# A change to a kernel

A Trainium2 kernel in raw Bass. Each change is traced through the code before it is run; then its result is given, and at the end why.

## The inputs

From the reference program:

~~~python
kernel_name = 'mk_adaln_ffn_d1_seqx_r2_6d2b80'
~~~

The reference program's inputs, by name, type and shape:

~~~text
x: float32 [4, 1024, 1024]
cond_2048: float32 [4, 1024]
L0_cond_W_ih: float32 [1024, 3072]
L0_cond_W_hh: float32 [1024, 3072]
L0_cond_b_ih: float32 [3072]
L0_cond_b_hh: float32 [3072]
L0_ffn_ln_gamma: float32 [1024]
L0_ffn_ln_beta: float32 [1024]
L0_ffn_spline_bases: float32 [64, 16, 16]
L0_ffn_spline_slopes: float32 [64, 16, 16]
L0_ffn_output_scale: float32 [64]
~~~

## The kernel

This version passes the check below. Parts that the changes do not touch are left out, as marked.

~~~python
import concourse.bass as bass
from concourse import mybir
from contextlib import ExitStack
F32 = mybir.dt.float32
F16 = mybir.dt.float16
BF16 = mybir.dt.bfloat16
I32 = mybir.dt.int32
ALU = mybir.AluOpType
ACT = mybir.ActivationFunctionType
AX = mybir.AxisListType
BATCH, SEQ, D = 4, 1024, 1024
P = 128
KB = D // P
CHUNKS = 16
LEN = SEQ // CHUNKS
TOKENS = BATCH * SEQ
SETS = 2
COLS = CHUNKS // SETS * BATCH
QUARTERS = P // COLS
QF = D // QUARTERS
# ... lines 21 to 26 stand in the diff
WARM = WARM_HEADS + WARM_FULL
# ... lines 28 to 33 stand in the diff
DIFF_TILE = DIFF_FROM // 2
EARLY = DIFF_TILE - 4
ENDS_TILES = ((0, EARLY), (EARLY, TILES - 2), (TILES - 2, TILES))
ENDS_STEPS = 15
ENDS_MOST = max(b - a for a, b in ENDS_TILES)
NT = 64
SLICE = D // NT
# ... lines 41 to 46 stand in the diff
BW = TOKENS // NBLK
TB = BW // P
CW = 512
CBLOCKS = 3 * D // CW
# ... lines 51 to 55 left out
def input_product(nc, ctx, t, W_ih, W_hh, b_ih, b_hh, xT, gi_dram, slopes, gamma, beta, gamma_t, beta_t,
                  out_scale, sign_dram, x_rows, hs_dram):
    def sb(name, shape, dt=F32):
        return ctx.enter_context(nc.sbuf_tensor(name, shape, dt))
    def sem(name):
        return ctx.enter_context(nc.semaphore(name))
    w_hi, w_lo = t["w_hi"], t["w_lo"]
# ... lines 63 to 83 left out
    rows_begun = sem("rows_begun")
# ... lines 85 to 88 left out
    with nc.Block() as block:
        @block.sync
        def _(sp):
# ... lines 92 to 94 left out
                    sp.wait_ge(w_lo_ready, j - 1)
                sp.dma_start(wstage[:, j % 2], w_piece(src.rearrange("(k p) n -> p k n", p=P), m)).then_inc(w_loaded[j % 2], 16)
            def load_x(n, k):
# ... lines 98 to 105 stand in the diff
            load_x(0, 2 * KX)
            load_x(0, 3 * KX)
            load_w(2, W_ih, 2)
            load_w(3, W_ih, 3)
            sp.dma_start(bias_row[:].rearrange("p q f -> p (q f)"), b_ih.broadcast_to([P, 3 * D])).then_inc(bias_loaded, 16)
            for q in range(QUARTERS):
                sp.dma_start(bias_h[:, q], b_hh[:, q * QW:q * QW + RZ].broadcast_to([P, RZ])).then_inc(bias_loaded, 16)
            for m in range(4, PIECES):
                load_w(m, W_ih, m)
            for q in range(QUARTERS):
                sp.dma_start(t["bias_hn"][q * COLS:(q + 1) * COLS, :],
                             b_hh[:, q * QW + RZ:(q + 1) * QW].broadcast_to([COLS, QF])).then_inc(rows_loaded, 16)
            sp.dma_start(slope_rows[:].rearrange("t j g -> t (j g)"), slopes[:]).then_inc(slopes_loaded, 16)
            sp.dma_start(t["gamma_s"][:], gamma.broadcast_to([P, D])).then_inc(rows_loaded, 16)
            sp.dma_start(t["beta_s"][:], beta.broadcast_to([P, D])).then_inc(rows_loaded, 16)
# ... lines 121 to 125 left out
            sp.sem_inc(wait_carrier, 1)
# ... lines 127 to 134 left out
            with sp.Fori(1, NBLK - 1) as n:
                sp.wait_ge(x_hi_ready, n * XPARTS + XPARTS)
                sp.sem_inc(wait_carrier, 1)
                sp.wait_ge(x_lo_ready, n * XPARTS + XPARTS)
                sp.sem_inc(wait_carrier, 1)
# ... lines 140 to 145 left out
            sp.wait_ge(rows_begun, (NBLK - 1) * 16)
        def split_w_hi(act, j, m):
            act.wait_ge(w_loaded[j % 2], 16 * (j // 2 + 1))
            nc.scalar.activation(w_piece(w_hi, m), wstage[:, j % 2], ACT.Copy, scale=W_SCALE).then_inc(w_hi_ready, 1)
        def split_x_hi(act, n, buf, k):
            act.wait_ge(x_loaded[k // KX], n * 16 + 16)
            nc.scalar.activation(x_hi[:, buf, k:k + KX], xstage[:, k:k + KX], ACT.Copy, scale=S_SCALE).then_inc(x_hi_ready, 1)
        def store_gi(act, n, e):
            cb, tb = divmod(e, TB)
            act.wait_ge(acc_free, n * ACCS + (BANKS + e + 1))
            act.dma_start(gi_dram[bass.ds(n * BW + tb * P, P), cb * CW:(cb + 1) * CW], out_stage[:, tb]).then_inc(gi_stored[tb], 16)
        @block.scalar
        def _(act):
# ... lines 159 to 170 left out
            with act.Fori(1, NBLK - 1, 2) as n:
                for u in range(2):
                    for e in range(ACCS):
                        if e == 8:
                            act.wait_ge(acc_ready, (n + u) * ACCS)
                            act.sem_inc(wait_carrier, 1)
# ... lines 177 to 204 left out
        def _(dve):
# ... lines 206 to 223 left out
            nc.vector.tensor_tensor(t["beta_s"][:], t["beta_s"][:], sign_b[:], ALU.mult).then_inc(rows_ready, 1)
# ... lines 225 to 240 left out
        def _(pe):
            def products(u, e, ks):
                cb, tb = divmod(e, TB)
                for k in ks:
                    hi, lo = x_hi[:, u, k, tb * P:(tb + 1) * P], x_lo[:, u, k, tb * P:(tb + 1) * P]
# ... lines 246 to 250 left out
            def whole(n, u, e):
                pe.wait_ge(acc_free, n * ACCS + (e + 1))
                products(u, e, range(KB)).then_inc(acc_ready, 1)
# ... lines 254 to 282 left out
def recurrence(nc, ctx, t, h0, gi_dram, sums_dram, states_dram, hs_dram, x_rows, y_rows, tables):
    def sb(name, shape, dt=F32):
        return ctx.enter_context(nc.sbuf_tensor(name, shape, dt))
    def pb(name, shape, dt=F32):
        return ctx.enter_context(nc.psum_tensor(name, shape, dt))
    def sem(name):
        return ctx.enter_context(nc.semaphore(name))
    def set_sems(name):
        return [sem(f"{name}_{'ab'[s]}") for s in range(SETS)]
    def slot_sems(name):
        return [[sem(f"{name}_{'ab'[s]}{u}") for u in range(2)] for s in range(SETS)]
# ... lines 294 to 302 stand in the diff
    not_z = sb("not_z", [P, SETS, QF])
    rn = sb("rn", [P, SETS, QF])
    n_sum = sb("n_sum", [P, SETS, QF])
    n_act = sb("n_act", [P, SETS, QF])
    z_old = sb("z_old", [P, SETS, QF])
# ... lines 308 to 317 left out
    h_tok = sb("h_tok", [P, D])
# ... lines 319 to 335 left out
    row_now = sb("row_now", [P, 1], I32)
    affine_left = sb("affine_left", [NT, 2, 2 * SLICE])
# ... lines 338 to 344 stand in the diff
    rz_bank = [pb(f"rz_bank{s}", [P, 512]) for s in range(SETS)]
    n_bank = [pb(f"n_bank{s}", [P, 512]) for s in range(SETS)]
# ... lines 347 to 361 stand in the diff
                         "pass_judged", "first_judged"))
    y_begun, y_added, h_tok_loaded, sum_ready, mean_ready, square_ready, var_ready, rstd_ready, shift_ready = (
        sem(n) for n in ("y_begun", "y_added", "h_tok_loaded", "sum_ready", "mean_ready", "square_ready", "var_ready",
# ... lines 365 to 372 left out
    FULL, HEADS, KEPT, DIFFS, LAST = range(5)
    def pair_of(p, i):
        return p * TILES + i + WARM // 2
    def steps_to(it, u):
        return it * 2 + (u + 1)
    def from_diffs(it):
# ... lines 379 to 384 stand in the diff
        body(0, True)
        eng.wait_ge(pass_judged, 1)
        eng.sem_inc(wait_carrier, 1)
        with eng.If(eng.value_load(flag[0:1, 0:1], min_val=0, max_val=P) > 0):
            with eng.Fori(1, CHUNKS + 1) as p:
                with eng.If(eng.value_load(flag[0:1, 0:1], min_val=0, max_val=P) > 0):
                    body(p, False)
                    eng.wait_ge(pass_judged, p + 1)
                    eng.sem_inc(wait_carrier, 1)
    with nc.Block() as block:
        def pe_products(s, w, state, first, closing):
            for bank, a, b in ((rz_bank[s], 0, RZ), (n_bank[s], RZ, QW)):
                for j in range(JB):
                    for q in range(QUARTERS):
                        last = nc.tensor.matmul(bank[q * COLS:(q + 1) * COLS, 0:b - a], state[:, s, j], w[:, j, q * QW + a:q * QW + b],
                                                start=first and j == 0, stop=closing and j == JB - 1, skip_group_check=True)
                if closing:
                    last.then_inc((rz_done if a == 0 else n_done)[s], 1)
# ... lines 403 to 408 stand in the diff
                    pe_products(s, w_lo, hi, False, False)
# ... lines 410 to 416 stand in the diff
                if after[s]:
                    after[s]()
        def pe_turn(pe, T):
            pe.wait_ge(hit_ready, T)
            pe.sem_inc(wait_carrier, 1)
            nc.tensor.transpose(hit_bank[0:NT, 0:P], hit[:], t["ident"][:]).then_inc(hit_turned, 1)
        def pe_affine(pe, p, batch):
            a, b = ENDS_TILES[batch]
            pe.wait_ge(hit_t_ready, p * TILES + b)
            pe.sem_inc(wait_carrier, 1)
# ... lines 427 to 431 left out
        def _(pe):
            pe.sem_inc(hit_turned, 1)
# ... lines 434 to 439 left out
            def one_pass(p, first):
# ... lines 441 to 462 left out
                nc.tensor.matmul(misc_bank[:, 64:65], t["ones"][:], gap_over[:], start=True, stop=True)\
                  .then_inc(gap_summed, 1)
                pe_turn(pe, T)
                pe_affine(pe, p, 2)
# ... lines 467 to 475 stand in the diff
            nc.scalar.activation(n_act[:, s], n_sum[:, s], ACT.Tanh).then_inc(n_ready[s], 1)
            if after_tanh:
                after_tanh()
# ... lines 479 to 484 stand in the diff
            nc.scalar.activation(state_out[:, s], flat(h_turned[:, s]), ACT.Copy, scale=S_SCALE).then_inc(state_out_ready[s], 1)
        def act_diff(act, it, u, s):
            act.wait_ge(hi_ready[s], steps_to(it, u) + 2)
            nc.scalar.activation(rz[:, s, 0:QF], flat(hi[:, s]), ACT.Square,
                                 accum_out=diff_norm2[:, s, bass.ds(from_diffs(it) + (u + 1), 1)]).then_inc(diff_seen[s], 1)
        def act_sum(act, T):
            act.wait_ge(h_tok_loaded, T * 16)
            nc.scalar.activation(xhat[:], h_tok[:], ACT.Copy, accum_out=row_sum[:]).then_inc(sum_ready, 1)
        def act_squares(act, T):
            act.wait_ge(sum_ready, T)
            nc.scalar.activation(neg_mean[:], row_sum[:], ACT.Copy, scale=-1.0 / D).then_inc(mean_ready, 1)
            act.wait_ge(mean_ready, T)
            nc.scalar.activation(xhat[:], h_tok[:], ACT.Square, bias=neg_mean[:], accum_out=square_sum[:]).then_inc(square_ready, 1)
# ... lines 498 to 509 left out
        def _(act):
            for s in range(SETS):
                act.sem_inc(hi_ready[s], 1)
            with act.Fori(0, WARM_HEADS // 2) as it:
                for u in range(2):
                    for s in range(SETS):
                        act_step(act, it, u, s, 0, HEADS)
            for s in range(SETS):
                act_keep(act, WARM_HEADS // 2 - 1, 1, s)
# ... lines 519 to 525 stand in the diff
                for s in range(SETS):
                    act.wait_ge(turned[s], steps_to(pair_of(p, -1), 1) + turns)
                    nc.scalar.activation(hi[:, s], h_turned[:, s], ACT.Copy, scale=S_SCALE).then_inc(hi_ready[s], 1)
# ... lines 529 to 531 left out
                def tile(i, modes, routed):
# ... lines 533 to 542 left out
                    act_step(act, it, 1, 1, turns, modes[1], after_gates=(lambda: act_hit(act, T - 1, i - 2)) if routed else None,
                             after_tanh=lambda: act_normalise(act, T, i - 1))
# ... lines 545 to 560 left out
                act_hit(act, T, TILES - 1)
            passes(act, one_pass)
# ... lines 563 to 595 stand in the diff
                dve.wait_ge(state_out_ready[s], it * 2 + (u + 1 - WARM_HEADS))
            nc.vector.transpose(flat(h_turned[:, s]), h_new).then_inc(turned[s], 1)
            if mode in (DIFFS, LAST):
                dve.wait_ge(turned[s], n + (seeds - 1))
                dve.wait_ge(warm_state_loaded[s][u], from_diffs(it) * 8 + 16 * (1 + u))
                if mode == DIFFS:
                    dve.wait_ge(diff_seen[s], from_diffs(it) + (u + 1))
                nc.vector.scalar_tensor_tensor(out=flat(hi[:, s]), in0=flat(h_turned[:, s]), scalar=S_SCALE, in1=warm_state[:, s, u],
# ... lines 604 to 609 stand in the diff
                                           op0=ALU.mult, op1=ALU.subtract).then_inc(lo_ready[s], 1)
        def dve_signed(dve, T):
            dve.wait_ge(xhat_ready, T)
            nc.vector.tensor_tensor(signed[:], xhat[:], t["gamma_s"][:], ALU.mult).then_inc(scaled_ready, 1)
            dve.wait_ge(scaled_ready, T)
            nc.vector.tensor_tensor(signed[:], signed[:], t["beta_s"][:], ALU.add).then_inc(signed_ready, 1)
        def dve_route(dve, T):
# ... lines 617 to 636 left out
            nc.vector.scalar_tensor_tensor(out=hit_ids[:], in0=keys[:], scalar=best[:], in1=t["tile_ids"][:],
                                           op0=ALU.is_equal, op1=ALU.mult, accum_out=tile_id[:]).then_inc(tile_id_ready, 1)
        def dve_ends(dve, p, batch, part):
# ... lines 640 to 647 left out
            def of_experts(ap):
                return ap.rearrange("p (i o) -> p i o", o=1).broadcast_to([P, n, NT])
            scaled, records = normal[:, 0:n], t["records"][:, a:b]
            low, high = tok_ends[:, 0, 0:n], tok_ends[:, 1, 0:n]
            hit_ends, by_expert = ends_hit[:, 0:n], ends_hit[:, 0:n].rearrange("p i t -> p t i")
# ... lines 653 to 658 stand in the diff
                dve.sem_inc(wait_carrier, 1)
                step(3, nc.vector.tensor_tensor(scaled, scaled, affine[:, a:b, 0:SLICE], ALU.mult))
                step(4, nc.vector.tensor_tensor(records, scaled, affine[:, a:b, SLICE:2 * SLICE], ALU.add))
# ... lines 662 to 671 left out
            else:
                step(13, nc.vector.tensor_tensor(hit_ends, hit_ends, miss[:, 0:n], ALU.subtract))
                step(14, nc.vector.tensor_reduce(batch_ends[:, 1], by_expert, AX.X, ALU.max))
                step(15, nc.vector.tensor_tensor(t["ends"][:, 1], batch_ends[:, 1], t["ends"][:, 1] if batch else batch_ends[:, 1], ALU.max))
        @block.vector
# ... lines 677 to 683 stand in the diff
                        dve_step(dve, it, u, s, 1, HEADS)
            for s in range(SETS):
                dve_low(dve, s, WARM_HEADS + 1)
                dve.sem_inc(lo_ready[s], WARM_HEADS)
# ... lines 688 to 692 left out
            def begin(p, first):
                last = steps_to(pair_of(p, -1), 1)
                for s in range(SETS):
# ... lines 696 to 704 stand in the diff
                    dve.wait_ge(start_shifted, 64)
                for s in range(SETS):
# ... lines 707 to 712 left out
            def one_pass(p, first):
# ... lines 714 to 734 left out
                if first:
                    tile(DIFF_TILE - 2, (FULL, FULL), True, 0)
                    tile(DIFF_TILE - 1, (FULL, LAST), True, 2)
                    with dve.Fori(DIFF_TILE, TILES) as i:
# ... lines 739 to 744 stand in the diff
                    dve.wait_ge(h_ready[s], last)
                nc.vector.tensor_copy(next_start[:, 1], h[:, 0, 1]).then_inc(start_step, 1)
                dve_route(dve, T - 1)
                if not first:
# ... lines 749 to 753 left out
                nc.vector.tensor_tensor(gap_all[:], next_start[:], h_start[:], ALU.subtract).then_inc(gap_step, 1)
# ... lines 755 to 757 left out
                if first:
                    for s in range(SETS):
                        dve.wait_ge(diff_seen[s], WARM_FULL + 1)
                    nc.vector.tensor_scalar(gap_beyond[:], gap[:], TOLERANCE, None, ALU.is_gt).then_inc(first_judged, 1)
                    nc.vector.tensor_tensor(diff_both[:], diff_norm2[:, 0], diff_norm2[:, 1], ALU.add).then_inc(first_judged, 1)
# ... lines 763 to 779 left out
        def pool_scale(pool, T, tile):
            pool.wait_ge(square_ready, T)
            pool.sem_inc(wait_carrier, 1)
            nc.gpsimd.tensor_scalar(var_eps[:], square_sum[:], 1.0 / D, LN_EPS, ALU.mult, ALU.add).then_inc(var_ready, 1)
            pool.wait_ge(var_ready, T)
            nc.gpsimd.tensor_tensor(rstd[:, one(tile)], var_eps[:], t["neg_half"][:], ALU.pow).then_inc(rstd_ready, 1)
            pool.wait_ge(rstd_ready, T)
            nc.gpsimd.tensor_tensor(shift[:, one(tile)], neg_mean[:], rstd[:, one(tile)], ALU.mult).then_inc(shift_ready, 1)
        def pool_add(pool, T, tile):
# ... lines 789 to 795 stand in the diff
            pool.wait_ge(row_known, T * 2 - 1)
            pool.sem_inc(wait_carrier, 1)
            nc.gpsimd.tensor_copy(row_now[:], row_f[:]).then_inc(row_known, 1)
            nc.gpsimd.tensor_copy(t["row_i"][:, one(tile)], row_f[:])
            nc.gpsimd.tensor_copy(hits[:, one(tile)].rearrange("p o t -> p (o t)"), hit[:]).then_inc(hit_kept, 1)
            pool.wait_ge(row_known, T * 2)
# ... lines 802 to 808 stand in the diff
            pool.sem_inc(wait_carrier, 1)
            nc.gpsimd.tensor_copy(t["picks"][:, one(tile)].rearrange("p o j -> p (o j)"), pick_now[:]).then_inc(pick_kept, 1)
        @block.gpsimd
# ... lines 812 to 822 stand in the diff
                ins.then_inc(split_step, 1)
                pool.wait_ge(split_step, done[0])
# ... lines 825 to 847 left out
            passes(pool, one_pass)
        def gi_rows(pos, s, q, a, b):
# ... lines 850 to 873 stand in the diff
        def store_h(sp, it, tile, s, u):
# ... lines 875 to 893 stand in the diff
            for q in range(QUARTERS):
# ... lines 895 to 902 stand in the diff
                sp.sem_inc(sums_stored[s], 16)
                sp.sem_inc(state_stored[s], 16)
# ... lines 905 to 907 left out
            sp.dma_start(curves, tables[:]).then_inc(curves_loaded, 16)
            for q in range(QUARTERS):
                sp.dma_start(next_start[q * COLS:q * COLS + BATCH, 0], h0[q]).then_inc(h0_loaded, 16)
# ... lines 911 to 915 left out
            for s in range(SETS):
                store_state(sp, WARM_HEADS // 2 - 1, s, 1)
            with sp.Fori(WARM_HEADS // 2, WARM // 2 - 1) as it:
# ... lines 919 to 925 stand in the diff
                for u in range(2):
# ... lines 927 to 933 stand in the diff
                if first:
                    shift_starts(sp, WARM // 2 - 1)
                begin_y(sp, 0)
                if first:
                    for s in range(SETS):
                        sp.wait_ge(sums_stored[s], (WARM_FULL + 1) * 16)
                        sp.wait_ge(state_stored[s], (WARM_FULL + 2) * 16)
                    for s in range(SETS):
                        load_state(sp, DIFF_FROM - 1, s, 1)
                def steps(i, after):
# ... lines 944 to 952 left out
                def next_diffs(i):
                    def load(s, u):
                        load_sums(sp, i * 2 + (2 + u), s, u)
                        sp.wait_ge(hi_ready[s], steps_to(pair_of(0, i), u) + 2)
                        sp.sem_inc(wait_carrier, 1)
                        load_state(sp, i * 2 + (2 + u), s, u)
                    return load
                def rows(i, load):
# ... lines 961 to 975 left out
                sp.wait_ge(y_added, p * (TILES * 16) + TILES * 16)
                sp.sem_inc(wait_carrier, 1)
            passes(sp, one_pass)
def spline(nc, ctx, t, y_slices):
    def sb(name, shape, dt=F32):
        return ctx.enter_context(nc.sbuf_tensor(name, shape, dt))
    def sem(name):
        return ctx.enter_context(nc.semaphore(name))
    rows, hits_t, curve_parts, row_i, records = t["rows"], t["hits_t"], t["curve_parts"], t["row_i"], t["records"]
# ... lines 985 to 1005 left out
    GROUPS, at = [], 0
    while at < TILES:
        GROUPS.append((at, min(at + (3 if len(GROUPS) % 2 else 4), TILES)))
        at = GROUPS[-1][1]
# ... lines 1010 to 1016 left out
    def curves_of(g):
        a, b = GROUPS[g]
        first = 4 * (g % 2)
        return curve_bank[:, first:first + b - a].rearrange("p i (j c g) -> p (i j) c g", c=2, g=GRID)
    with nc.Block() as block:
# ... lines 1022 to 1049 left out
        def _(dve):
# ... lines 1051 to 1058 left out
            split_exactly(nc.vector, dve, [row_parts[:, i] for i in range(3)], [row_left[:, i] for i in range(2)],
                          rows[:, ROW_SCALE:ROW], step).then_inc(rows_split, 1)
            def wide(ap):
                return ap.rearrange("p (i o) -> p i o", o=1).broadcast_to([P, ap.shape[1], SLICE])
            def cells(n):
                a, b = CELLS[n]
                s = slice(a, b)
                scale, tile_id, low, high = (per_tok[:, s, f] for f in range(4))
# ... lines 1067 to 1086 left out
            def choose(g):
# ... lines 1088 to 1095 left out
                base, slope = (curve[:, :, c, 0].rearrange("p (i j) -> p i j", j=SLICE) for c in range(2))
                step(nc.vector.tensor_tensor(rise[:, s], slope, local[:, s], ALU.mult))
                nc.vector.tensor_tensor(value[:, s], base, rise[:, s], ALU.add).then_inc(curve_used, 1)
                dve.wait_ge(curve_used, g + 1)
                nc.vector.tensor_tensor(delta[:, s], value[:, s], wide(per_tok[:, s, 0]), ALU.mult).then_inc(delta_ready, 1)
# ... lines 1101 to 1106 left out
        def _(pool):
            for g, (a, b) in enumerate(GROUPS):
                pool.wait_ge(delta_ready, g + 1)
                for i in range(a, b):
                    pool.indirect_dma_start(out=y_slices[:], out_offset=bass.IndirectOffsetOnAxis(ap=row_i[:, i:i + 1], axis=0),
                                            in_=delta[:, i], in_offset=None, compute_op=ALU.add).then_inc(added, 16)
            pool.wait_ge(added, 16 * TILES)
def constants(nc, t):
    made = t["const_made"]
    with nc.Block() as block:
        @block.gpsimd
        def _(pool):
            nc.gpsimd.memset(t["ident"][:], 0.0).then_inc(made, 1)
# ... lines 1120 to 1140 stand in the diff
            "w_hi": ([P, KB, 3 * D], F16), "w_lo": ([P, KB, 3 * D], F16),
# ... lines 1142 to 1148 stand in the diff
        t = {n: ctx.enter_context(nc.sbuf_tensor(n, s, d)) for n, (s, d) in shapes.items()}
        t["const_made"] = ctx.enter_context(nc.semaphore("const_made"))
        constants(nc, t)
        with ExitStack() as phase:
# ... lines 1153 to 1157 left out
        t["row_i"] = ctx.enter_context(nc.sbuf_tensor("row_i", [P, TILES], I32))
        t["affine_parts"] = ctx.enter_context(nc.sbuf_tensor("affine_parts", [NT, 3, 2 * SLICE], BF16))
        t["hits"] = ctx.enter_context(nc.sbuf_tensor("hits", [P, TILES, NT], BF16))
        t["records"] = ctx.enter_context(nc.sbuf_tensor("records", [P, TILES, SLICE], F32))
        t["ends"] = ctx.enter_context(nc.sbuf_tensor("ends", [P, 2, NT], F32))
        t["hits_t"] = ctx.enter_context(nc.sbuf_tensor("hits_t", [NT, TILES, P], BF16))
# ... lines 1164 to 1172 stand in the diff
    import concourse.bacc as bacc
    from concourse.bass_utils import run_bass_kernel_spmd
    def lay(a):
        return np.ascontiguousarray(a)
    def by_quarter(a):
        a = np.asarray(a)
        return a.reshape(-1, 3, QUARTERS, QF).transpose(0, 2, 1, 3).reshape(-1, 3 * D)
    x = np.asarray(x)
    steps = x.reshape(BATCH, CHUNKS // SETS, SETS, TILES, 2, D)
# ... lines 1182 to 1188 stand in the diff
        "gamma": lay(np.asarray(L0_ffn_ln_gamma).reshape(1, D)), "beta": lay(np.asarray(L0_ffn_ln_beta).reshape(1, D)),
        "gamma_t": lay(np.asarray(L0_ffn_ln_gamma).reshape(NT, SLICE)),
        "beta_t": lay(np.asarray(L0_ffn_ln_beta).reshape(NT, SLICE)),
        "slopes": lay(np.asarray(L0_ffn_spline_slopes).reshape(NT, SLICE * GRID)),
        "tables": lay(np.stack([np.asarray(L0_ffn_spline_bases).reshape(NT, SLICE, GRID),
                                np.asarray(L0_ffn_spline_slopes).reshape(NT, SLICE, GRID)], axis=2).reshape(NT, -1)),
        "out_scale": lay(np.asarray(L0_ffn_output_scale).reshape(NT, 1)),
# ... lines 1196 to 1203 stand in the diff
~~~

## The check

Each version is built for the chip and then run in the instruction-level simulator with its race detector on. The run must end, and the outputs must be finite and agree with the reference within bounds. A version can fail by a data race, a semaphore race, a deadlock, NaN or inf, wrong values, a read of memory that it has not written, or a refusal by the build. The simulator fills memory that was never written with NaN and refuses most reads of bytes that still belong to an earlier tile.

## Change 1, to the kernel above

~~~diff
--- before.py
+++ after.py
@@ -21,6 +21,7 @@
 JB = QF // COLS
 QW = 3 * QF
 RZ = 2 * QF
+RECORD = QW + QF
 POS = SETS * COLS
 WARM_HEADS = 24
 WARM_FULL = 20
@@ -28,6 +29,7 @@
 TILES = LEN // 2
 W_SCALE, S_SCALE = 1024.0, 256.0
 UNSCALE = 1.0 / (W_SCALE * S_SCALE)
+SUM_SCALE = 16.0
 TOLERANCE = 2.0 ** -20
 DIFF_BOUND = 2.0 ** -8
 DIFF_FROM = LEN - WARM_FULL
@@ -41,6 +43,7 @@
 GRID = 16
 PER_CLUSTER = 8
 CLUSTERS = NT // PER_CLUSTER
+QSLICES = QF // SLICE
 LN_EPS = 1e-5
 BIG = 1e30
 NBLK = 8
@@ -98,8 +101,8 @@
                 sp.dma_start(xstage[:, k:k + KX], xT.rearrange("(k p) n -> p k n", p=P)[:, k:k + KX, bass.ds(n * BW, BW)])\
                   .then_inc(x_loaded[k // KX], 16)
             def begin_rows(i, count):
-                sp.dma_start(hs_dram[bass.ds(i, count)].rearrange("i p f -> (i p) f"),
-                             x_rows[bass.ds(i, count)].rearrange("i p f -> (i p) f")).then_inc(rows_begun, 16)
+                sp.dma_start(hs_dram[bass.ds(i, count)].rearrange("i q p f -> (i q p) f"),
+                             x_rows[bass.ds(i, count)].rearrange("i q p f -> (i q p) f")).then_inc(rows_begun, 16)
             for j in range(2):
                 load_w(j, W_ih, j)
                 load_x(0, j * KX)
@@ -294,9 +297,10 @@
     w_hi, w_lo, h, hi, flag = t["w_hi"], t["w_lo"], t["h"], t["hi"], t["flag"]
     lo = sb("lo", [P, SETS, JB, COLS], F16)
     h_turned = sb("h_turned", [P, SETS, JB, COLS])
-    gi = sb("gi", [P, SETS, 2, QW])
-    gi_n = sb("gi_n", [P, SETS, 2, QF])
+    gi = sb("gi", [P, SETS, 2, RECORD])
     sums = sb("sums", [P, SETS, QW])
+    saved = sb("saved", [P, SETS, 2, QW], F16)
+    saved_in = [[gi[:, s, u, 0:QW].bitcast(F16).rearrange("p (a f) -> p a f", a=2) for u in range(2)] for s in range(SETS)]
     warm_state = sb("warm_state", [P, SETS, 2, QF])
     state_out = warm_state[:, :, 0]
     rz = sb("rz", [P, SETS, RZ])
@@ -338,7 +342,7 @@
     normal = sb("normal", [P, ENDS_MOST, SLICE])
     tok_ends = sb("tok_ends", [P, 2, ENDS_MOST])
     miss = sb("miss", [P, ENDS_MOST, NT])
-    ends_hit = sb("ends_hit", [P, ENDS_MOST, NT])
+    ends_hit = saved[:].rearrange("p s a f -> p (s a f)").bitcast(F32)[:, 0:ENDS_MOST * NT].rearrange("p (i t) -> p i t", t=NT)
     batch_ends = sb("batch_ends", [P, 2, NT])
     curves, *curves_left = (a[0:NT, 0:2 * SLICE * GRID] for a in (xhat, signed, h_tok))
     rstd, shift, hits, hits_t = t["rstd"], t["shift"], t["hits"], t["hits_t"]
@@ -347,15 +351,15 @@
     hit_bank = pb("hit_bank", [P, 512])
     misc_bank = pb("misc_bank", [P, 512])
     affine = pb("affine", [P, TILES, 2 * SLICE])
-    gi_loaded, gi_n_loaded, warm_state_loaded, h_stored = (
-        slot_sems(n) for n in ("gi_loaded", "gi_n_loaded", "warm_state_loaded", "h_stored"))
+    gi_loaded, warm_state_loaded, h_stored = (slot_sems(n) for n in ("gi_loaded", "warm_state_loaded", "h_stored"))
     rz_done, n_done = set_sems("rz_done"), set_sems("n_done")
     rz_sum_ready, hn_ready, rn_ready, n_sum_ready, z_old_ready, new_n_ready, h_ready, turned = (
         set_sems(n) for n in ("rz_sum_ready", "hn_ready", "rn_ready", "n_sum_ready", "z_old_ready", "new_n_ready", "h_ready", "turned"))
     rz_ready, not_z_ready, n_ready, hi_ready, lo_ready = (
         set_sems(n) for n in ("rz_ready", "not_z_ready", "n_ready", "hi_ready", "lo_ready"))
-    sums_stored, state_out_ready, state_stored, diff_seen = (
-        set_sems(n) for n in ("sums_stored", "state_out_ready", "state_stored", "diff_seen"))
+    saved_hi_ready, saved_lo_ready = set_sems("saved_hi_ready"), set_sems("saved_lo_ready")
+    sums_stored, gi_kept, state_out_ready, state_stored, diff_seen = (
+        set_sems(n) for n in ("sums_stored", "gi_kept", "state_out_ready", "state_stored", "diff_seen"))
     curves_loaded, split_step = sem("curves_loaded"), sem("split_step")
     h0_loaded, start_shifted, start_step, gap_step, gap_ready, gap_summed, pass_judged, first_judged = (
         sem(n) for n in ("h0_loaded", "start_shifted", "start_step", "gap_step", "gap_ready", "gap_summed",
@@ -379,6 +383,8 @@
         return it * 2 - pair_of(0, DIFF_TILE) * 2
     def one(i):
         return slice(i, i + 1) if isinstance(i, int) else bass.ds(i, 1)
+    def whole(rows, tile):
+        return rows[one(tile)].rearrange("o q p f -> (o q p) f")
     def flat(ap):
         return ap.rearrange("p j f -> p (j f)")
     def passes(eng, body):
@@ -403,6 +409,17 @@
         def pe_step(pe, it, u, seeds, mode=FULL):
             for s in range(SETS):
                 before = it * 2 + (u + seeds)
+                if mode == DIFFS:
+                    pe.wait_ge(gi_loaded[s][u], it * 64 + 64)
+                    pe.sem_inc(wait_carrier, 1)
+                    pe.wait_ge(not_z_ready[s], it * 2 + u)
+                    pe.sem_inc(wait_carrier, 1)
+                    pe.wait_ge(rn_ready[s], it * 2 + u)
+                    pe.sem_inc(wait_carrier, 1)
+                    for bank, a, b in ((rz_bank[s], 0, RZ), (n_bank[s], RZ, QW)):
+                        for part in range(2):
+                            nc.tensor.matmul(bank[:, 0:b - a], t["ident_sum"][:], saved_in[s][u][:, part, a:b],
+                                             start=part == 0, stop=False, skip_group_check=True)
                 pe.wait_ge(hi_ready[s], before)
                 if mode == FULL:
                     pe_products(s, w_hi, hi, True, False)
@@ -410,7 +427,7 @@
                     pe.wait_ge(lo_ready[s], before)
                     pe_products(s, w_hi, lo, False, True)
                 else:
-                    pe_products(s, w_hi, hi, True, True)
+                    pe_products(s, w_hi, hi, mode == HEADS, True)
                 yield s
         def pe_run(pe, it, u, seeds, mode=FULL, after=(None, None)):
             for s in pe_step(pe, it, u, seeds, mode):
@@ -467,9 +484,14 @@
             passes(pe, one_pass)
         def act_step(act, it, u, s, turns, mode=FULL, after_gates=None, after_tanh=None):
             n = steps_to(it, u)
-            act.wait_ge(rz_sum_ready[s], n)
-            nc.scalar.activation(rz[:, s], sums[:, s, 0:RZ], ACT.Sigmoid).then_inc(rz_ready[s], 1)
-            nc.scalar.activation(not_z[:, s], sums[:, s, QF:RZ], ACT.Sigmoid, scale=-1.0).then_inc(not_z_ready[s], 1)
+            if mode == DIFFS:
+                act.wait_ge(rz_done[s], n)
+                nc.scalar.activation(rz[:, s], rz_bank[s][:], ACT.Sigmoid, scale=UNSCALE).then_inc(rz_ready[s], 1)
+                nc.scalar.activation(not_z[:, s], rz_bank[s][:, QF:RZ], ACT.Sigmoid, scale=-UNSCALE).then_inc(not_z_ready[s], 1)
+            else:
+                act.wait_ge(rz_sum_ready[s], n)
+                nc.scalar.activation(rz[:, s], sums[:, s, 0:RZ], ACT.Sigmoid).then_inc(rz_ready[s], 1)
+                nc.scalar.activation(not_z[:, s], sums[:, s, QF:RZ], ACT.Sigmoid, scale=-1.0).then_inc(not_z_ready[s], 1)
             if after_gates:
                 after_gates()
             act.wait_ge(n_sum_ready[s], n)
@@ -479,6 +501,10 @@
             if mode not in (DIFFS, LAST):
                 act.wait_ge(turned[s], n + turns)
                 nc.scalar.activation(hi[:, s], h_turned[:, s], ACT.Copy, scale=S_SCALE).then_inc(hi_ready[s], 1)
+        def act_save(act, it, u, s):
+            act.wait_ge(hn_ready[s], steps_to(it, u))
+            act.wait_ge(sums_stored[s], it * 32 + (u * 16 + 16 - WARM_HEADS * 16))
+            nc.scalar.activation(saved[:, s, 0], sums[:, s], ACT.Copy, scale=SUM_SCALE).then_inc(saved_hi_ready[s], 1)
         def act_keep(act, it, u, s):
             act.wait_ge(turned[s], steps_to(it, u))
             act.wait_ge(state_stored[s], it * 32 + (u * 16 + 32 - WARM_HEADS * 16))
@@ -519,7 +545,7 @@
             with act.Fori(WARM_HEADS // 2, WARM // 2) as it:
                 for u in range(2):
                     for s in range(SETS):
-                        act_step(act, it, u, s, 0)
+                        act_step(act, it, u, s, 0, after_tanh=lambda: act_save(act, it, u, s))
                         act_keep(act, it, u, s)
             def one_pass(p, first):
                 turns = p + 1
@@ -563,33 +589,35 @@
         def dve_step(dve, it, u, s, seeds, mode=FULL):
             n = steps_to(it, u)
             h_old, h_new = h[:, s, 1 - u], h[:, s, u]
-            dve.wait_ge(rz_done[s], n)
-            dve.wait_ge(gi_loaded[s][u], it * 64 + 64)
-            if mode == KEPT:
-                dve.wait_ge(sums_stored[s], it * 32 + (u * 16 + 16 - WARM_HEADS * 16))
-            nc.vector.scalar_tensor_tensor(out=sums[:, s, 0:RZ], in0=rz_bank[s][:], scalar=UNSCALE, in1=gi[:, s, u, 0:RZ],
-                                           op0=ALU.mult, op1=ALU.add).then_inc(rz_sum_ready[s], 1)
-            dve.wait_ge(n_done[s], n)
-            nc.vector.scalar_tensor_tensor(out=sums[:, s, RZ:QW], in0=n_bank[s][:, 0:QF], scalar=UNSCALE,
-                                           in1=gi[:, s, u, RZ:QW] if mode == DIFFS else t["bias_hn"][:],
-                                           op0=ALU.mult, op1=ALU.add).then_inc(hn_ready[s], 1)
-            dve.wait_ge(rz_ready[s], n)
-            dve.wait_ge(hn_ready[s], n)
-            nc.vector.tensor_tensor(rn[:, s], sums[:, s, RZ:QW], rz[:, s, 0:QF], ALU.mult).then_inc(rn_ready[s], 1)
+            if mode == DIFFS:
+                dve.wait_ge(n_done[s], n)
+                dve.wait_ge(rz_ready[s], n)
+                nc.vector.scalar_tensor_tensor(out=rn[:, s], in0=n_bank[s][:, 0:QF], scalar=UNSCALE, in1=rz[:, s, 0:QF],
+                                               op0=ALU.mult, op1=ALU.mult).then_inc(rn_ready[s], 1)
+            else:
+                dve.wait_ge(rz_done[s], n)
+                dve.wait_ge(gi_loaded[s][u], it * 64 + 64)
+                nc.vector.scalar_tensor_tensor(out=sums[:, s, 0:RZ], in0=rz_bank[s][:], scalar=UNSCALE, in1=gi[:, s, u, 0:RZ],
+                                               op0=ALU.mult, op1=ALU.add).then_inc(rz_sum_ready[s], 1)
+                dve.wait_ge(n_done[s], n)
+                nc.vector.scalar_tensor_tensor(out=sums[:, s, RZ:QW], in0=n_bank[s][:, 0:QF], scalar=UNSCALE, in1=t["bias_hn"][:],
+                                               op0=ALU.mult, op1=ALU.add).then_inc(hn_ready[s], 1)
+                dve.wait_ge(rz_ready[s], n)
+                dve.wait_ge(hn_ready[s], n)
+                nc.vector.tensor_tensor(rn[:, s], sums[:, s, RZ:QW], rz[:, s, 0:QF], ALU.mult).then_inc(rn_ready[s], 1)
             dve.wait_ge(rn_ready[s], n)
             if mode == DIFFS:
-                dve.wait_ge(gi_n_loaded[s][u], from_diffs(it) * 32 + 64)
-            nc.vector.tensor_tensor(n_sum[:, s], rn[:, s], gi_n[:, s, u] if mode == DIFFS else gi[:, s, u, RZ:QW], ALU.add)\
+                dve.wait_ge(gi_loaded[s][u], it * 64 + 64)
+            nc.vector.tensor_tensor(n_sum[:, s], rn[:, s], gi[:, s, u, QW:RECORD] if mode == DIFFS else gi[:, s, u, RZ:QW], ALU.add)\
               .then_inc(n_sum_ready[s], 1)
-            if mode != HEADS:
-                nc.vector.tensor_tensor(z_old[:, s], rz[:, s, QF:RZ], h_old, ALU.mult).then_inc(z_old_ready[s], 1)
+            nc.vector.tensor_tensor(z_old[:, s], rz[:, s, QF:RZ], h_old, ALU.mult).then_inc(z_old_ready[s], 1)
             dve.wait_ge(not_z_ready[s], n)
             dve.wait_ge(n_ready[s], n)
             nc.vector.tensor_tensor(new_n[:, s], not_z[:, s], n_act[:, s], ALU.mult).then_inc(new_n_ready[s], 1)
             dve.wait_ge(z_old_ready[s], n)
             dve.wait_ge(new_n_ready[s], n)
             if mode not in (HEADS, KEPT):
-                dve.wait_ge(h_stored[s][u], it * 64 + (64 - pair_of(0, 0) * 64))
+                dve.wait_ge(h_stored[s][u], it * 16 + (16 - pair_of(0, 0) * 16))
             nc.vector.tensor_tensor(h_new, new_n[:, s], z_old[:, s], ALU.add).then_inc(h_ready[s], 1)
             dve.wait_ge(h_ready[s], n)
             if mode == KEPT:
@@ -604,6 +632,10 @@
                                                op0=ALU.mult, op1=ALU.subtract).then_inc(hi_ready[s], 1)
             elif mode != HEADS:
                 dve_low(dve, s, n + seeds)
+            if mode == KEPT:
+                dve.wait_ge(saved_hi_ready[s], it * 2 + (u + 1 - WARM_HEADS))
+                nc.vector.scalar_tensor_tensor(out=saved[:, s, 1], in0=sums[:, s], scalar=SUM_SCALE, in1=saved[:, s, 0],
+                                               op0=ALU.mult, op1=ALU.subtract).then_inc(saved_lo_ready[s], 1)
         def dve_low(dve, s, n):
             dve.wait_ge(hi_ready[s], n)
             nc.vector.scalar_tensor_tensor(out=lo[:, s], in0=h_turned[:, s], scalar=S_SCALE, in1=hi[:, s],
@@ -653,6 +685,8 @@
             if part == 0:
                 dve.wait_ge(pick_kept, p * TILES + (b + 1))
                 dve.sem_inc(wait_carrier, 1)
+                for s in range(SETS):
+                    dve.wait_ge(sums_stored[s], (WARM_FULL + 1) * 16)
                 step(1, nc.vector.tensor_tensor(scaled, t["picks"][:, a:b], of_slice(rstd[:, a:b]), ALU.mult))
                 step(2, nc.vector.tensor_tensor(scaled, scaled, of_slice(shift[:, a:b]), ALU.add))
                 dve.wait_ge(affine_ready, p * len(ENDS_TILES) + (batch + 1))
@@ -677,7 +711,7 @@
         def _(dve):
             for s in range(SETS):
                 for u in range(2):
-                    dve.sem_inc(h_stored[s][u], 64)
+                    dve.sem_inc(h_stored[s][u], 16)
             with dve.Fori(0, WARM_HEADS // 2) as it:
                 for u in range(2):
                     for s in range(SETS):
@@ -696,9 +730,8 @@
                     dve.wait_ge(lo_ready[s], last + (p + 1))
                     if first:
                         dve.wait_ge(state_out_ready[s], WARM_FULL + 1)
-                        dve.wait_ge(sums_stored[s], WARM_FULL * 16 + 16)
                     else:
-                        dve.wait_ge(h_stored[s][1], p * (TILES * 64) + 64)
+                        dve.wait_ge(h_stored[s][1], p * (TILES * 16) + 16)
                 if first:
                     nc.vector.tensor_copy(next_start[:, 1], h[:, 0, 1]).then_inc(start_step, 1)
                     dve.wait_ge(start_step, 1)
@@ -739,6 +772,8 @@
                         tile(i, (DIFFS, DIFFS), True)
                     for s in range(SETS):
                         dve.sem_inc(lo_ready[s], WARM_FULL + 1)
+                        dve.sem_inc(rz_sum_ready[s], WARM_FULL)
+                        dve.sem_inc(hn_ready[s], WARM_FULL)
                 T = p * TILES + TILES
                 last = steps_to(pair_of(p, TILES - 1), 1)
                 for s in range(SETS):
@@ -789,7 +824,8 @@
             pool.wait_ge(h_tok_loaded, T * 16)
             pool.wait_ge(y_begun, T * 16)
             pool.sem_inc(wait_carrier, 1)
-            pool.dma_start(y_rows[one(tile)].rearrange("o p f -> p (o f)"), h_tok[:], accum_op=ALU.add).then_inc(y_added, 16)
+            pool.dma_start(whole(y_rows, tile), whole(hs_dram, tile), accum_op=ALU.add, max_dma_last_dim=4096)\
+              .then_inc(y_added, 16)
         def pool_keep(pool, T, tile):
             pool.wait_ge(tile_id_ready, T)
             nc.gpsimd.tensor_tensor(row_f[:], tile_id[:], t["token_row"][:, one(tile)], ALU.add).then_inc(row_known, 1)
@@ -802,7 +838,7 @@
             pool.wait_ge(pick_kept, T)
             pool.sem_inc(wait_carrier, 1)
             pool.indirect_dma_start(out=pick_now[:], out_offset=None,
-                                    in_=hs_dram.rearrange("i p (t j) -> (i p t) j", j=SLICE),
+                                    in_=hs_dram.rearrange("i q p (k j) -> (i q p k) j", j=SLICE),
                                     in_offset=bass.IndirectOffsetOnAxis(ap=row_now[:, 0:1], axis=0)).then_inc(picked, 16)
         def pool_pick(pool, T, tile):
             pool.wait_ge(picked, T * 16)
@@ -812,11 +848,6 @@
         def _(pool):
             pool.sem_inc(hit_kept, 1)
             pool.sem_inc(pick_kept, 1)
-            with pool.Fori(0, WARM_HEADS // 2) as it:
-                for u in range(2):
-                    for s in range(SETS):
-                        pool.wait_ge(rz_ready[s], steps_to(it, u))
-                        nc.gpsimd.tensor_tensor(z_old[:, s], rz[:, s, QF:RZ], h[:, s, 1 - u], ALU.mult).then_inc(z_old_ready[s], 1)
             done = [0]
             def step(ins):
                 done[0] += 1
@@ -850,24 +881,27 @@
             return gi_dram[bass.ds(pos * POS + s * COLS, COLS), q * QW + a:q * QW + b]
         def load_gi(sp, pos, s, u):
             for q in range(QUARTERS):
-                sp.dma_start(gi[q * COLS:(q + 1) * COLS, s, u], gi_rows(pos, s, q, 0, QW)).then_inc(gi_loaded[s][u], 16)
-        def gi_used(sp, it, s, u):
+                sp.dma_start(gi[q * COLS:(q + 1) * COLS, s, u, 0:QW], gi_rows(pos, s, q, 0, QW)).then_inc(gi_loaded[s][u], 16)
+        def gi_used(sp, it, s, u, kept=False):
             sp.wait_ge(n_sum_ready[s], steps_to(it, u))
+            if kept:
+                sp.wait_ge(gi_kept[s], it * 32 + (u * 16 + 16 - WARM_HEADS * 16))
+                sp.sem_inc(wait_carrier, 1)
             sp.sem_inc(wait_carrier, 1)
         def store_sums(sp, it, s, u):
-            sp.wait_ge(hn_ready[s], steps_to(it, u))
+            record = sums_dram[bass.ds(it * 2 + (u - WARM_HEADS), 1), s].rearrange("o p f -> p (o f)")
+            sp.dma_start(record[:, QW:RECORD], gi[:, s, u, RZ:QW]).then_inc(gi_kept[s], 16)
+            sp.wait_ge(saved_lo_ready[s], it * 2 + (u + 1 - WARM_HEADS))
             sp.sem_inc(wait_carrier, 1)
-            sp.dma_start(sums_dram[bass.ds(it * 2 + (u - WARM_HEADS), 1), s].rearrange("o p f -> p (o f)"), sums[:, s])\
-              .then_inc(sums_stored[s], 16)
+            sp.dma_start(record[:, 0:QW], saved[:, s].rearrange("p a f -> p (a f)").bitcast(F32)).then_inc(sums_stored[s], 16)
         def store_state(sp, it, s, u):
             sp.wait_ge(state_out_ready[s], it * 2 + (u + 2 - WARM_HEADS))
             sp.sem_inc(wait_carrier, 1)
             sp.dma_start(states_dram[bass.ds(it * 2 + (u + 1 - WARM_HEADS), 1), s].rearrange("o p f -> p (o f)"), state_out[:, s])\
               .then_inc(state_stored[s], 16)
         def load_sums(sp, pos, s, u):
-            sp.dma_start(gi[:, s, u], sums_dram[bass.ds(pos - DIFF_FROM, 1), s].rearrange("o p f -> p (o f)")).then_inc(gi_loaded[s][u], 64)
-            for q in range(QUARTERS):
-                sp.dma_start(gi_n[q * COLS:(q + 1) * COLS, s, u], gi_rows(pos, s, q, RZ, QW)).then_inc(gi_n_loaded[s][u], 16)
+            sp.dma_start(gi[:, s, u], sums_dram[bass.ds(pos - DIFF_FROM, 1), s].rearrange("o p f -> p (o f)"))\
+              .then_inc(gi_loaded[s][u], 64)
         def load_state(sp, pos, s, u):
             sp.dma_start(warm_state[:, s, u], states_dram[bass.ds(pos - (DIFF_FROM - 1), 1), s].rearrange("o p f -> p (o f)"))\
               .then_inc(warm_state_loaded[s][u], 16)
@@ -875,19 +909,19 @@
             sp.wait_ge(h_ready[s], steps_to(it, u))
             sp.sem_inc(wait_carrier, 1)
             at = (u * SETS + s) * COLS
-            for q in range(QUARTERS):
-                sp.dma_start(hs_dram[bass.ds(tile, 1), at:at + COLS, q * QF:(q + 1) * QF].rearrange("o t f -> t (o f)"),
-                             h[q * COLS:(q + 1) * COLS, s, u]).then_inc(h_stored[s][u], 16)
+            sp.dma_start(hs_dram[bass.ds(tile, 1), :, at:at + COLS].rearrange("o q t f -> (o q) t f"), h[:, s, u])\
+              .then_inc(h_stored[s][u], 16)
         def load_h_tok(sp, T, tile):
             for s in range(SETS):
                 for u in range(2):
-                    sp.wait_ge(h_stored[s][u], T * 64 + 64)
+                    sp.wait_ge(h_stored[s][u], T * 16 + 16)
                     sp.sem_inc(wait_carrier, 1)
             sp.wait_ge(y_added, T * 16 - 16)
             sp.sem_inc(wait_carrier, 1)
             sp.wait_ge(xhat_ready, T - 1)
             sp.sem_inc(wait_carrier, 1)
-            sp.dma_start(h_tok[:], hs_dram[bass.ds(tile, 1)].rearrange("o p f -> p (o f)")).then_inc(h_tok_loaded, 16)
+            sp.dma_start(h_tok[:].rearrange("p (q f) -> p q f", q=QUARTERS), hs_dram[bass.ds(tile, 1)].rearrange("o q p f -> p (o q) f"))\
+              .then_inc(h_tok_loaded, 16)
         def shift_starts(sp, it):
             sp.wait_ge(h_ready[1], steps_to(it, 1))
             sp.sem_inc(wait_carrier, 1)
@@ -895,8 +929,7 @@
                 sp.dma_start(next_start[q * COLS + BATCH:(q + 1) * COLS, 0], h[q * COLS:(q + 1) * COLS - BATCH, 1, 1])\
                   .then_inc(start_shifted, 16)
         def begin_y(sp, tile):
-            sp.dma_start(y_rows[one(tile)].rearrange("o p f -> (o p) f"), x_rows[one(tile)].rearrange("o p f -> (o p) f"))\
-              .then_inc(y_begun, 16)
+            sp.dma_start(whole(y_rows, tile), whole(x_rows, tile)).then_inc(y_begun, 16)
         @block.sync
         def _(sp):
             for s in range(SETS):
@@ -919,7 +952,7 @@
                 for u in range(2):
                     for s in range(SETS):
                         store_sums(sp, it, s, u)
-                        gi_used(sp, it, s, u)
+                        gi_used(sp, it, s, u, True)
                         load_gi(sp, it * 2 + (LEN - WARM + 2 + u), s, u)
                         store_state(sp, it, s, u)
             def one_pass(p, first):
@@ -927,7 +960,7 @@
                     for s in range(SETS):
                         if first:
                             store_sums(sp, WARM // 2 - 1, s, u)
-                        gi_used(sp, pair_of(p, -1), s, u)
+                        gi_used(sp, pair_of(p, -1), s, u, first)
                         load_gi(sp, u, s, u)
                         if first:
                             store_state(sp, WARM // 2 - 1, s, u)
@@ -1120,21 +1153,25 @@
             pool.wait_ge(made, 1)
             nc.gpsimd.affine_select(out=t["ident"][:], in_=t["ident"][:], compare_op=ALU.not_equal, fill=1.0, base=0,
                                     pattern=[[-1, P]], channel_multiplier=1)
+            nc.gpsimd.memset(t["ident_sum"][:], 0.0).then_inc(made, 1)
+            pool.wait_ge(made, 2)
+            nc.gpsimd.affine_select(out=t["ident_sum"][:], in_=t["ident_sum"][:], compare_op=ALU.not_equal,
+                                    fill=W_SCALE * S_SCALE / SUM_SCALE, base=0, pattern=[[-1, P]], channel_multiplier=1)
             nc.gpsimd.memset(t["ones"][:], 1.0)
             nc.gpsimd.memset(t["neg_half"][:], -0.5)
             nc.gpsimd.iota(t["tile_ramp"][:], pattern=[[-1, CLUSTERS], [-PER_CLUSTER, PER_CLUSTER]], base=TILE_UNIT - 1, channel_multiplier=0,
                            allow_small_or_imprecise_dtypes=True)
-            nc.gpsimd.iota(t["tile_ids"][:], pattern=[[1, NT]], base=0, channel_multiplier=0,
+            nc.gpsimd.iota(t["tile_ids"][:], pattern=[[P * QSLICES, QUARTERS], [1, QSLICES]], base=0, channel_multiplier=0,
                            allow_small_or_imprecise_dtypes=True)
-            nc.gpsimd.iota(t["token_row"][:], pattern=[[P * NT, TILES]], base=0, channel_multiplier=NT,
+            nc.gpsimd.iota(t["token_row"][:], pattern=[[P * NT, TILES]], base=0, channel_multiplier=QSLICES,
                            allow_small_or_imprecise_dtypes=True)
             nc.gpsimd.iota(t["rows"][:, ROW_ID:ROW_ID + 1], pattern=[[0, 1]], base=0, channel_multiplier=1,
                            allow_small_or_imprecise_dtypes=True)
 def program(nc, xT, x_rows, h0, W_ih, W_hh, b_ih, b_hh, gamma, beta, gamma_t, beta_t, slopes, tables, out_scale, y):
     gi_dram = nc.dram_tensor("gi_scratch", [TOKENS, 3 * D], F32, kind="Internal").ap()
-    sums_dram = nc.dram_tensor("sums_scratch", [WARM_FULL, SETS, P, QW], F32, kind="Internal").ap()
+    sums_dram = nc.dram_tensor("sums_scratch", [WARM_FULL, SETS, P, RECORD], F32, kind="Internal").ap()
     states_dram = nc.dram_tensor("states_scratch", [WARM_FULL + 1, SETS, P, QF], F32, kind="Internal").ap()
-    hs_dram = nc.dram_tensor("hs_scratch", [TILES, P, D], F32, kind="Internal").ap()
+    hs_dram = nc.dram_tensor("hs_scratch", [TILES, QUARTERS, P, QF], F32, kind="Internal").ap()
     sign_dram = nc.dram_tensor("sign_scratch", [NT, SLICE], F32, kind="Internal").ap()
     with ExitStack() as ctx:
         shapes = {
@@ -1142,7 +1179,7 @@
             "h": ([P, SETS, 2, QF], F32), "hi": ([P, SETS, JB, COLS], F16),
             "flag": ([1, 1], I32), "bias_hn": ([P, QF], F32),
             "gamma_s": ([P, D], F32), "beta_s": ([P, D], F32),
-            "ident": ([P, P], F32), "ones": ([P, P], F32), "neg_half": ([P, 1], F32),
+            "ident": ([P, P], F32), "ident_sum": ([P, P], F16), "ones": ([P, P], F32), "neg_half": ([P, 1], F32),
             "tile_ramp": ([P, NT], F32), "tile_ids": ([P, NT], F32),
             "token_row": ([P, TILES], F32), "rows": ([NT, ROW], F32),
         }
@@ -1164,9 +1201,9 @@
         t["curve_parts"] = ctx.enter_context(nc.sbuf_tensor("curve_parts", [NT, 3, 2 * SLICE * GRID], BF16))
         with ExitStack() as phase:
             recurrence(nc, phase, t, h0, gi_dram, sums_dram, states_dram, hs_dram, x_rows,
-                       y.rearrange("(i p) f -> i p f", p=P), tables)
+                       y, tables)
         with ExitStack() as phase:
-            spline(nc, phase, t, y.rearrange("r (t j) -> (r t) j", j=SLICE))
+            spline(nc, phase, t, y.rearrange("i q p (k j) -> (i q p k) j", j=SLICE))
 def kernel(x, cond_2048, L0_cond_W_ih, L0_cond_W_hh, L0_cond_b_ih, L0_cond_b_hh, L0_ffn_ln_gamma, L0_ffn_ln_beta,
            L0_ffn_spline_bases, L0_ffn_spline_slopes, L0_ffn_output_scale):
     import numpy as np
@@ -1182,7 +1219,8 @@
     w_hh = by_quarter(L0_cond_W_hh).reshape(QUARTERS, JB, COLS, 3 * D).transpose(1, 0, 2, 3).reshape(D, 3 * D)
     arrays = {
         "xT": lay(steps.transpose(5, 3, 4, 2, 1, 0).reshape(D, TOKENS)),
-        "x_rows": lay(steps.transpose(3, 4, 2, 1, 0, 5).reshape(TILES, P, D)),
+        "x_rows": lay(steps.reshape(BATCH, CHUNKS // SETS, SETS, TILES, 2, QUARTERS, QF)
+                      .transpose(3, 5, 4, 2, 1, 0, 6).reshape(TILES, QUARTERS, P, QF)),
         "h0": lay(np.asarray(cond_2048).reshape(BATCH, QUARTERS, QF).transpose(1, 0, 2)),
         "W_ih": lay(by_quarter(L0_cond_W_ih)), "W_hh": lay(w_hh),
         "b_ih": lay(by_quarter(L0_cond_b_ih)), "b_hh": lay(by_quarter(L0_cond_b_hh)),
@@ -1196,8 +1234,8 @@
     }
     nc = bacc.Bacc("TRN2", target_bir_lowering=False, num_devices=1)
     args = [nc.dram_tensor(f"in_{n}", a.shape, mybir.dt.from_np(a.dtype), kind="ExternalInput").ap() for n, a in arrays.items()]
-    y = nc.dram_tensor("y", (TOKENS, D), F32, kind="ExternalOutput").ap()
+    y = nc.dram_tensor("y", (TILES, QUARTERS, P, QF), F32, kind="ExternalOutput").ap()
     program(nc, *args, y)
     got = run_bass_kernel_spmd(nc, [{f"in_{n}": a for n, a in arrays.items()}], core_ids=[0]).results[0]["y"]
-    got = np.asarray(got).reshape(TILES, 2, SETS, CHUNKS // SETS, BATCH, D)
-    return lay(got.transpose(4, 3, 2, 0, 1, 5).reshape(BATCH, SEQ, D))
+    got = np.asarray(got).reshape(TILES, QUARTERS, 2, SETS, CHUNKS // SETS, BATCH, QF)
+    return lay(got.transpose(5, 4, 3, 0, 2, 1, 6).reshape(BATCH, SEQ, D))
~~~

### Trace

1. The hunks, in order.
- Constants: RECORD = 768+256 = 1024, SUM_SCALE 16, QSLICES = 256/16 = 16.
- `begin_rows`, `x_rows`, `hs_dram`, `y` take the layout [TILES, QUARTERS, P, QF].
- `gi` widens to RECORD, `gi_n` goes, `saved` (F16) comes, `ends_hit` becomes a view of `saved`.
- Semaphores: `gi_n_loaded` goes; `saved_hi_ready`, `saved_lo_ready`, `gi_kept` come.
- PE in DIFFS adds identity products into `rz_bank`, `n_bank`; ACT reads `rz_bank`; DVE DIFFS is shorter.
- `act_save` and a DVE residue fill `saved`; `z_old` in HEADS moves from Pool to DVE.
- `h_stored` counts go from 64 to 16; Pool adds y from `hs_dram`.
- SP: `store_sums` stores in two DMAs, `load_sums` uses one, `gi_used` gains `kept`.
- Constants `ident_sum`, `tile_ids`, `token_row`; host layouts.

2. Space of the alias. `saved` holds 2·2·768 = 3072 F16, 1536 fp32 words; `ends_hit` needs 18·64 = 1152. `gi_n` frees 4096 bytes per partition, `gi` gains 4096, `saved` costs 6144, and the old `ends_hit` of 4608 goes. Growth is small.

3. Is the alias still being stored when `dve_ends` uses it? Part 0 waits `sums_stored[s]` at 21·16 = 336. The initial increment of 16 plus 20 stores of 16 gives 336, so the last store of `saved` has landed.

4. Identity products. `saved_in` views 768 fp32 words as 1536 F16, [P, 2, 768]. `ident_sum` is 1024·256/16 = 16384, finite in F16. The output is 512 columns for r and z, 256 for n, each in one bank. Part 0 has start, part 1 does not, and `pe_products(..., mode == HEADS, True)` in DIFFS adds. The Trainium skill says start clears the bits over the bank in the written quadrants; here all four quadrants are cleared once, before the four quarter products, so the sum is kept.

5. Can PE write a bank that is still read? In DIFFS at it=44/2+22=44, u=0, it waits `not_z_ready` ≥ 88 and `rn_ready` ≥ 88, the counts of the preceding LAST step. Both ACT reads of `rz_bank` precede the `not_z_ready` increment, and the DVE read of `n_bank` precedes or is the `rn_ready` one. Within the step ACT waits `rz_done` and DVE waits `n_done`. No collision.

6. Counters skipped in DIFFS: `rz_sum_ready` and `hn_ready` are not raised in 10 tiles, 20 steps; DVE adds WARM_FULL = 20 to each after the loop. Later passes therefore meet `steps_to`. This count holds.

7. `act_save`, first trip it=12, u=0: `sums_stored` ≥ 384+16−384 = 16, the initial value. It waits `hn_ready` 25, then writes `saved[:, s, 0]`. DVE waits `saved_hi_ready` ≥ 1 and writes the low half; SP waits `saved_lo_ready` ≥ 1. At u=1 the wait is 32, the first store. The next DVE write of `sums` follows DVE's own residue, which itself waited for ACT's read. Through `sums_stored` ACT waits only for the `saved_lo_ready` of the previous step, so no cycle appears.

8. `z_old` on DVE in HEADS: `dve.wait_ge(rz_ready[s], n)` stands before `rn`, so `rz` is ready. `h_old` was completed before `turned`. Removing Pool's loop leaves `z_old_ready` raised once per step.

9. y: Pool now adds from `hs_dram`, after `h_tok_loaded`, which SP issues only after all four `h_stored` ≥ T·16+16. The next pass rewrites the rows only after SP's wait on `y_added` at the end of the pass. Row ids: tile·128·64 + q·128·16 + p·16 + k agrees with `tile_ids` and `token_row`.

10. `store_h` has destination [4, 32, 256] in HBM against source [128, 256]. Element order agrees, q·32+t; whether the builder accepts the differing dims cannot be settled from the printed lines.

11. `store_sums`. Before: `sp.wait_ge(hn_ready[s], steps_to(it, u))`, then a store of `sums`. Now the first line is `sp.dma_start(record[:, QW:RECORD], gi[:, s, u, RZ:QW])`, with no wait ahead of it; the `saved_lo_ready` wait comes after. Who has seen the load of those `gi` bytes land? The load is SP's own `load_gi`, raising `gi_loaded[s][u]` by 64 in four DMAs. Only DVE waits on that (`it * 64 + 64`), in the same step, and PE in DIFFS.

12. A middle trip, it=13, u=0, s=0. `gi[:, 0, 0]` was loaded at it=12 after `gi_used(12, 0, 0)`. SP's later waits are `saved_lo_ready`, `n_sum_ready`, `gi_kept` and `state_out_ready` of steps 24 and 25, the last being set 1 of step 25. DVE waits `gi_loaded[0][0]` ≥ 13·64+64 only in `dve_step(13, 0, 0)`, after those steps. ACT and PE in KEPT add no wait on it. So none of the waits SP has passed is on that load's own `gi_loaded[0][0]` count.

13. Does the queue order the two DMAs? Both are issued by SP, but the Trainium skill says, under DMA ordering, that a DMA reading what an earlier DMA wrote may see stale data even on the same queue, and that only the completion semaphore orders them. The queue alone leaves the read unordered with the write.

14. The other end: u=0, s=1 follows `state_out_ready` of set 0, step it·2, and likewise has no wait on `gi_loaded[1][0]` ahead of it. In the last pair, it=21, the same call in `one_pass` has no such wait either. `gi_used(..., True)` waits `gi_kept` only after the store is issued, so for that same store it guards the overwrite after the read, not the load before it.

15. Weighing. Banks, counters, aliases and row ids close. The one open access that the printed lines decide is the store of `gi[:, s, u, RZ:QW]` against its own load; the loads were issued about two steps ahead, so the values may well be right, but no wait on `gi_loaded` stands ahead of the store. The shape in step 10 is a smaller doubt. The forecast is a data race on `gi` reported by the detector.

Verdict before the run: it fails with a data race (chance of passing: 17 in 100).

### Result

The version failed with a data race.

~~~text
RaceCondition: Single-core race (core 0)
READ(gi) without proper synchronization with prior op WRITE(gi) that updates gi_loaded_a0 to 784, but this READ only waited on gi_loaded_a0 >= 768. Both are SDMA packets (numbered per (queue, engine) ring, over the whole run, in the order their producers registered them): prior is packets on HWDGE queue of SP (qSPDynamicHW) engines 0,1,2,3,4,5,6,7,8,9,10,11,12,13,14,15 (#301 on engine 0); current is packets on HWDGE queue of SP (qSPDynamicHW) engines 0,1,2,3,4,5,6,7,8,9,10,11,12,13,14,15 (#319 on engine 0): the two DMAs spray these bytes over their engines differently (or the simulator does no [cut]
Prior Instruction I-13350 :  SP DMACopy out=[dt.float32@gi_set:[[4096, 32], [1, 768]], R64[SP_bcreg0_lo:SP_bcreg0_hi]] in=[dt.float32@gi_scratch_set:R[SP_tmp_13348][[3072, 32], [1, 768]], R64[SP_bcreg0_lo:SP_bcreg0_hi]] queue=qSPDynamicHW mode=Copy oob_is_err=True cce_op=AluOpType.bypass single_packet=False ant_dge_precooked=True  update:S[gi_loaded_a0]+=16
Current Instruction I-13465 :  SP DMACopy out=[dt.float32@sums_scratch_set:R[SP_tmp_13463][[1024, 128], [1, 256]], R64[SP_bcreg1_lo:SP_bcreg1_hi]] in=[dt.float32@gi_set+512:[[4096, 128], [1, 256]], R64[SP_bcreg1_lo:SP_bcreg1_hi]] queue=qSPDynamicHW mode=Copy oob_is_err=True cce_op=AluOpType.bypass single_packet=False ant_dge_precooked=True  update:S[gi_kept_a]+=16
~~~

## Trying a fix

Steps 11 to 14 found it. I-13465 is the gi_kept_a store in store_sums; I-13350 is the first quarter of load_gi, taking gi_loaded_a0 to 784 = 12*64+16, above the 768 waited for. All four quarters require it*64+64 before that store, in both callers.

~~~diff
--- before.py
+++ after.py
@@ -891,4 +891,6 @@
         def store_sums(sp, it, s, u):
             record = sums_dram[bass.ds(it * 2 + (u - WARM_HEADS), 1), s].rearrange("o p f -> p (o f)")
+            sp.wait_ge(gi_loaded[s][u], it * 64 + 64)
+            sp.sem_inc(wait_carrier, 1)
             sp.dma_start(record[:, QW:RECORD], gi[:, s, u, RZ:QW]).then_inc(gi_kept[s], 16)
             sp.wait_ge(saved_lo_ready[s], it * 2 + (u + 1 - WARM_HEADS))
~~~

At it=12 SP now waits for 832, so all four loads have landed before the store reads gi. The next load into that slot is issued by SP after this wait, and the awaited one was issued earlier, so neither a semaphore race nor a deadlock follows. The loop and the last pair both use store_sums. The risk left is a fault in DIFFS, the ends_hit alias or the new layouts, which this early stop hid; the printed counts for these close. Chance of passing: 77 in 100.

The patched version passed the check.

The run confirms that the wait on `gi_loaded[s][u]` removes the reported race and that the faults the forecast feared do not appear; the patched version was not run on a chip. It cures the fault with the full count and keeps the whole change. It gives up only the freedom to issue that store before its load has landed. Placing the store after the `saved_lo_ready` wait would also do, since DVE passes the same count first.

## Why change 1 failed

The rule is the Trainium skill's, on DMA ordering: a DMA that reads what an earlier DMA writes is not ordered after that write even on one queue, and only the full completion count shows that the data has landed. Before the change `store_sums` read `sums` after `hn_ready` and never touched `gi`, so it needed no wait on the load. A chip may therefore store stale `gi`, though the long lead makes it unlikely; not run.

The trace in hindsight. The forecast of the trace was right. Steps 11 to 13 decided it, and for the first KEPT store, it = 12, u = 0, s = 0, they hold. The trace worked it = 13 (count 896); the message reports the earlier trip, it = 12, whose first store comes before any wait on `gi_kept`: SP's knowledge of the load stopped at 11·64+64, the wait DVE made at it = 11. Step 5 names the wrong reader for the LAST step: there ACT reads `sums`, and DVE is the one that reads `rz_bank`. Its conclusion stands, because ACT waits for DVE's `rz_sum_ready` before it raises `not_z_ready`; the two ACT reads of `rz_bank` belong to the DIFFS steps. Recounted and holding: 336 in step 3, 1152 of 1536 words in step 2, 16384 in step 4, 88 in step 5, 20 steps in step 6.

The runs settle the doubt of step 10: the kernel was built, and the patched version passes with that `store_h` access. The first load's issue lies in left-out lines, but the message names it.

To carry over. When a store on a DMA queue is redirected to read a buffer that another DMA fills, check that the issuing queue itself, or an event it has waited on, has seen that load's full completion count. Here the dropped wait on `hn_ready` would have covered it, because DVE waits for the full `gi_loaded` count before it raises `hn_ready` in a KEPT step.
